# A change to a kernel

A Trainium2 kernel in raw Bass. Each change is traced through the code before it is run; then its result is given, and at the end why.

## The inputs

From the reference program:

~~~python
kernel_name = 'mk_flamingo_gated_d1_seqx_r8_bb7a4f'
~~~

The reference program's inputs, by name, type and shape:

~~~text
x: float32 [16, 128, 256]
ctx_2048: float32 [16, 128, 256]
g_xattn: float32 [1]
g_ffn: float32 [1]
L0_xattn_time_decay: float32 [256]
L0_xattn_time_first: float32 [256]
L0_ffn_gate_w: float32 [16, 256]
L0_ffn_w_gate: float32 [16, 176, 256]
L0_ffn_w_up: float32 [16, 176, 256]
L0_ffn_w_down: float32 [16, 256, 176]
~~~

## The kernel

This version passes the check below.

~~~python
from contextlib import ExitStack
import concourse.bass as bass
from concourse import mybir
F32 = mybir.dt.float32
F32R = mybir.dt.float32r
ALU = mybir.AluOpType
ACT = mybir.ActivationFunctionType
AX = mybir.AxisListType
P = 128
SEQS, STEPS, CH = 16, 128, 256
EXPERTS, FEAT, TOPK = 16, 176, 6
CC = CH // P
TOKENS = SEQS * STEPS
MAIN = 384
TOK = 512
BLOCKS = (TOKENS - TOK) // MAIN + 1
TILES = EXPERTS * FEAT // P
WCOLS = 3 * CH
STAGE = 4
PAD = EXPERTS + 2
EPS = 1e-5
EARLY = 9
EARLY_LN = 5
W_FIRST = 11
RECIPS = 4
def owners(j):
    f0, f1 = j * P, (j + 1) * P
    return [(e, max(f0, e * FEAT) - f0, min(f1, (e + 1) * FEAT) - f0) for e in range(f0 // FEAT, (f1 - 1) // FEAT + 1)]
class Signal:
    def __init__(self, sem, per):
        self.sem, self.per = sem, per
    def at(self, b, k=None):
        return b * self.per + (self.per if k is None else k)
def first(b):
    return isinstance(b, int) and b == 0
def width(b):
    return TOK if isinstance(b, int) and b == BLOCKS - 1 else MAIN
def program(nc, x_tok, x_chan, v_chan, w_all, gate_w, decay_u, gates, out):
    cw_rows = nc.dram_tensor("cw_rows", (BLOCKS, EXPERTS, TOK), F32, kind="Internal").ap()
    with ExitStack() as ctx:
        def sb(name, shape, dt=F32):
            return ctx.enter_context(nc.sbuf_tensor(name, shape, dt))
        def signal(name, per=1):
            return Signal(ctx.enter_context(nc.semaphore(name)), per)
        w_hi = sb("w_hi", [P, TILES, WCOLS], F32R)
        w_lo = sb("w_lo", [P, TILES, WCOLS], F32R)
        w_raw = sb("w_raw", [P, STAGE, WCOLS])
        xk = sb("xk", [P, TOK // STEPS, CH])
        v_a = sb("v_a", [P, CC * TOK])
        x_x1 = sb("x_x1", [P, CC * TOK])
        e1_h = sb("e1_h", [P, CC * TOK])
        b_h = sb("b_h", [P, CC * TOK])
        e2_den = sb("e2_den", [P, CC * TOK])
        num_y = sb("num_y", [P, CC * TOK])
        decay = sb("decay", [P, CC * TOK])
        x1 = sb("x1", [P, CC * TOK])
        h_hi = sb("h_hi", [P, CC, TOK], F32R)
        h_lo = sb("h_lo", [P, CC, TOK], F32R)
        cw_b = sb("cw_b", [P, 2, TOK])
        a32 = sb("a32", [P, 2, TOK])
        a_hi = sb("a_hi", [P, 2, TOK], F32R)
        a_lo = sb("a_lo", [P, 2, TOK], F32R)
        ident = sb("ident", [P, P])
        gw = sb("gw", [P, CC, EXPERTS])
        params = sb("params", [P, 2, CC])
        g_raw = sb("g_raw", [P, 2])
        g_tanh = sb("g_tanh", [P, 2])
        decay_col = sb("decay_col", [P, 2, CC])
        u_min = sb("u_min", [P, CC])
        u_max = sb("u_max", [P, CC])
        c1 = sb("c1", [P, CC])
        minus_half = sb("minus_half", [P, TOK // STEPS])
        carrier = sb("carrier", [P, 1])
        v0 = sb("v0", [P, CC * TOK // STEPS])
        bn = sb("bn", [P, TOK // STEPS, 6])
        mv = sb("mv", [P, TOK // STEPS, 2])
        var_eps = sb("var_eps", [P, TOK // STEPS])
        rs = sb("rs", [P, TOK // STEPS])
        lmax = sb("lmax", [P, TOK // STEPS])
        lsub = sb("lsub", [P, TOK // STEPS, EXPERTS])
        ex = sb("ex", [P, TOK // STEPS, PAD])
        esum = sb("esum", [P, TOK // STEPS])
        rsum = sb("rsum", [P, TOK // STEPS])
        top = sb("top", [P, TOK // STEPS, 8])
        rest = sb("rest", [P, TOK // STEPS, PAD])
        cw = sb("cw", [P, TOK // STEPS, EXPERTS])
        def chan(buf, b):
            return buf[:, 0:CC * width(b)].rearrange("p (c t) -> p c t", c=CC)
        def seqs(buf, b):
            return buf[:, 0:CC * width(b)].rearrange("p (s t) -> p s t", t=STEPS)
        def flat(buf, b):
            return buf[:, 0:CC * width(b)]
        def tokm(buf, b):
            return buf[:, 0:CC * width(b)].rearrange("p (n c) -> p n c", c=CH)
        ps_gate = ctx.enter_context(nc.psum_tensor("ps_gate", [P, 2, TOK], F32))
        ps_up = ctx.enter_context(nc.psum_tensor("ps_up", [P, 2, TOK], F32))
        ps_y = ctx.enter_context(nc.psum_tensor("ps_y", [P, CC, TOK], F32))
        ps_mix = ctx.enter_context(nc.psum_tensor("ps_mix", [P, CC, TOK], F32))
        ps_tok = ps_mix[:, :, :].rearrange("p c (n k) -> p (c n) k", k=CH)
        params_in = signal("params_in")
        w_in = [signal(f"w_in{i}") for i in range(STAGE)]
        w_hi_ready, w_lo_ready = signal("w_hi_ready"), signal("w_lo_ready")
        ident_zero, ident_ready, half_ready = signal("ident_zero"), signal("ident_ready"), signal("half_ready")
        dve_const, act_const, decay_exp, u_ready = (signal("dve_const"), signal("act_const"),
                                                    signal("decay_exp"), signal("u_ready"))
        xk_in, v_in, x_in = signal("xk_in", 16), signal("v_in", 16), signal("x_in", 16)
        k_bn, k_mv, k_eps, k_rs, k_norm = (signal("k_bn"), signal("k_mv"), signal("k_eps"),
                                          signal("k_rs"), signal("k_norm"))
        k_turned, e1_ready, e2_ready = signal("k_turned"), signal("e1_ready"), signal("e2_ready")
        ev_ready, ev2_ready, v0_kept = signal("ev_ready"), signal("ev2_ready"), signal("v0_kept")
        sum_a, sum_b, num_ready, den_ready = (signal("sum_a"), signal("sum_b"), signal("num_ready"),
                                              signal("den_ready"))
        rden_ready, y_ready, y0_ready, x1_new = (signal("rden_ready"), signal("y_ready"), signal("y0_ready"),
                                                 signal("x1_new"))
        x1_turned, h_bn, h_mv, h_eps, h_rs, h_norm = (signal("x1_turned"), signal("h_bn"), signal("h_mv"),
                                                     signal("h_eps"), signal("h_rs"), signal("h_norm"))
        h_turned, h_ready, logits_ready = signal("h_turned"), signal("h_ready"), signal("logits_ready")
        lmax_ready, lsub_ready, ex_ready = signal("lmax_ready"), signal("lsub_ready"), signal("ex_ready")
        esum_ready, rsum_ready, top_ready, top_cut = (signal("esum_ready"), signal("rsum_ready"),
                                                      signal("top_ready"), signal("top_cut"))
        rest_ready, cw_raw, cw_ready = signal("rest_ready"), signal("cw_raw"), signal("cw_ready")
        cw_turned, cw_copied, cw_stored = signal("cw_turned"), signal("cw_copied"), signal("cw_stored", 16)
        h_hi_ready, h_lo_ready, x1_kept = signal("h_hi_ready", CC), signal("h_lo_ready", CC), signal("x1_kept")
        gate_done, up_done, down_done = signal("gate_done", TILES), signal("up_done", TILES), signal("down_done", TILES)
        silu_ready, gu_ready, act_ready = signal("silu_ready", TILES), signal("gu_ready", TILES), signal("act_ready", TILES)
        a_hi_ready, a_lo_ready = signal("a_hi_ready", TILES), signal("a_lo_ready", TILES)
        cw_in = [signal(f"cw_in{i}", 16 * sum(len(owners(j)) for j in range(i, TILES, 2))) for i in range(2)]
        out_ready, stored = signal("out_ready"), signal("stored", 16)
        def cw_arrived(b, j):
            return cw_in[j % 2].at(b, 16 * sum(len(owners(i)) for i in range(j % 2, j + 1, 2)))
        block = ctx.enter_context(nc.Block())
        @block.sync
        def _(sp):
            def load_w(j):
                if j >= STAGE:
                    sp.wait_ge(w_lo_ready.sem, j - STAGE + 1)
                sp.dma_start(w_raw[:, j % STAGE, :], w_all[j]).then_inc(w_in[j % STAGE].sem, 16)
            def store_cw(b):
                sp.wait_ge(cw_copied.sem, cw_copied.at(b))
                sp.dma_start(cw_rows[bass.ds(b, 1), :, 0:width(b)].rearrange("a e t -> (a e) t"),
                             e2_den[0:EXPERTS, 0:width(b)]).then_inc(cw_stored.sem, 16)
            def spread_cw(b, j):
                n = b * TILES + j
                if j == 0:
                    sp.wait_ge(cw_stored.sem, cw_stored.at(b))
                if not (first(b) and j < 2):
                    sp.wait_ge(act_ready.sem, n - 1)
                for e, p0, p1 in owners(j):
                    row = cw_rows[bass.ds(b, 1), e, 0:width(b)]
                    sp.dma_start(cw_b[p0:p1, j % 2, 0:width(b)],
                                 row.broadcast_to([p1 - p0, width(b)])).then_inc(cw_in[j % 2].sem, 16)
            def store_result(b):
                sp.wait_ge(out_ready.sem, out_ready.at(b))
                sp.dma_start(out[:, :, bass.ds(b * MAIN, width(b))], chan(x1, b)).then_inc(stored.sem, 16)
            def tiles(b):
                for j in range(2, TILES):
                    spread_cw(b, j)
                    if first(b) and j - 2 + EARLY + STAGE < TILES:
                        load_w(j - 2 + EARLY + STAGE)
            def through(b):
                tiles(b)
                store_cw(b + 1)
                spread_cw(b + 1, 0)
                spread_cw(b + 1, 1)
                store_result(b)
            sp.dma_start(params[:, :, :], decay_u).then_inc(params_in.sem, 16)
            sp.dma_start(gw[:, :, :], gate_w).then_inc(params_in.sem, 16)
            sp.dma_start(g_raw[:, 0:1], gates[0:1].partition_broadcast(P)).then_inc(params_in.sem, 16)
            sp.dma_start(g_raw[:, 1:2], gates[1:2].partition_broadcast(P)).then_inc(params_in.sem, 16)
            for j in range(W_FIRST):
                load_w(j)
            store_cw(0)
            spread_cw(0, 0)
            spread_cw(0, 1)
            for j in range(W_FIRST, EARLY + STAGE):
                load_w(j)
            through(0)
            with sp.Fori(1, BLOCKS - 2) as b:
                through(b)
            through(BLOCKS - 2)
            tiles(BLOCKS - 1)
            store_result(BLOCKS - 1)
            sp.wait_ge(stored.sem, stored.at(BLOCKS - 1))
        @block.tensor
        def _(pe):
            def product(dst, pairs, start, stop):
                for i, ((s_hi, s_lo), (m_hi, m_lo)) in enumerate(pairs):
                    nc.tensor.matmul(dst, s_hi, m_hi, start=start and i == 0, stop=False)
                    nc.tensor.matmul(dst, s_hi, m_lo, start=False, stop=False)
                    last = nc.tensor.matmul(dst, s_lo, m_hi, start=False, stop=stop and i == len(pairs) - 1)
                return last
            def weights(j, part, c):
                cols = slice(part * CH + c * P, part * CH + (c + 1) * P)
                return w_hi[:, j, cols], w_lo[:, j, cols]
            def turn_k(b):
                pe.wait_ge(k_norm.sem, k_norm.at(b))
                if not first(b):
                    pe.wait_ge(cw_copied.sem, cw_copied.at(b - 1))
                for c in range(CC):
                    for n in range(width(b) // P):
                        mm = nc.tensor.transpose(ps_mix[:, c, n * P:(n + 1) * P], xk[:, n, c * P:(c + 1) * P],
                                                 ident[:, :])
                mm.then_inc(k_turned.sem, 1)
            def turn_x1(b):
                pe.wait_ge(x1_new.sem, x1_new.at(b))
                pe.wait_ge(e2_ready.sem, e2_ready.at(b))
                for n in range(width(b) // P):
                    for c in range(CC):
                        mm = nc.tensor.transpose(ps_tok[:, n, c * P:(c + 1) * P],
                                                 chan(x_x1, b)[:, c, n * P:(n + 1) * P], ident[:, :])
                mm.then_inc(x1_turned.sem, 1)
            def turn_h(b):
                pe.wait_ge(h_norm.sem, h_norm.at(b))
                for c in range(CC):
                    for n in range(width(b) // P):
                        mm = nc.tensor.transpose(ps_mix[:, c, n * P:(n + 1) * P],
                                                 tokm(e1_h, b)[:, n, c * P:(c + 1) * P], ident[:, :])
                mm.then_inc(h_turned.sem, 1)
            def logits(b):
                pe.wait_ge(h_ready.sem, h_ready.at(b))
                for n in range(width(b) // P):
                    for c in range(CC):
                        mm = nc.tensor.matmul(ps_mix[:, 1, n * EXPERTS:(n + 1) * EXPERTS],
                                              chan(b_h, b)[:, c, n * P:(n + 1) * P], gw[:, c, :],
                                              start=(c == 0), stop=(c == CC - 1))
                mm.then_inc(logits_ready.sem, 1)
            def turn_cw(b):
                pe.wait_ge(cw_ready.sem, cw_ready.at(b))
                for n in range(width(b) // P):
                    mm = nc.tensor.transpose(ps_mix[0:EXPERTS, 0, n * P:(n + 1) * P], cw[:, n, :], ident[:, :])
                mm.then_inc(cw_turned.sem, 1)
            def mix(b, slot):
                if slot == 4:
                    turn_k(b)
                if slot == 14:
                    turn_x1(b)
                if slot == 17:
                    turn_h(b)
                if slot == 18:
                    logits(b)
                if slot == 20:
                    turn_cw(b)
            def gate_up(b, j):
                n = b * TILES + j
                h = [(h_hi[:, c, 0:width(b)], h_lo[:, c, 0:width(b)]) for c in range(CC)]
                if first(b):
                    pe.wait_ge(w_lo_ready.sem, j + 1)
                if j == 0:
                    pe.wait_ge(h_lo_ready.sem, h_lo_ready.at(b))
                if not (first(b) and j < 2):
                    pe.wait_ge(silu_ready.sem, n - 1)
                product(ps_gate[:, j % 2, 0:width(b)], [(weights(j, 0, c), h[c]) for c in range(CC)],
                        True, True).then_inc(gate_done.sem, 1)
                if not (first(b) and j < 2):
                    pe.wait_ge(gu_ready.sem, n - 1)
                product(ps_up[:, j % 2, 0:width(b)], [(weights(j, 1, c), h[c]) for c in range(CC)],
                        True, True).then_inc(up_done.sem, 1)
            def down(b, j):
                n = b * TILES + j
                pe.wait_ge(a_lo_ready.sem, n + 1)
                if j == 0 and not first(b):
                    pe.wait_ge(out_ready.sem, out_ready.at(b - 1))
                a = (a_hi[:, j % 2, 0:width(b)], a_lo[:, j % 2, 0:width(b)])
                for c in range(CC):
                    mm = product(ps_y[:, c, 0:width(b)], [(weights(j, 2, c), a)], j == 0, j == TILES - 1)
                mm.then_inc(down_done.sem, 1)
            def tiles(b, ahead):
                for j in range(1, TILES):
                    gate_up(b, j)
                    if j >= 2:
                        down(b, j - 2)
                    if ahead:
                        mix(b + 1, j)
                down(b, TILES - 2)
            def through(b):
                tiles(b, True)
                gate_up(b + 1, 0)
                down(b, TILES - 1)
            pe.wait_ge(ident_ready.sem, 1)
            for slot in range(TILES):
                if slot == 18:
                    pe.wait_ge(params_in.sem, 64)
                if slot == 20:
                    gate_up(0, 0)
                mix(0, slot)
            through(0)
            with pe.Fori(1, BLOCKS - 2) as b:
                through(b)
            through(BLOCKS - 2)
            tiles(BLOCKS - 1, False)
            down(BLOCKS - 1, TILES - 1)
        @block.scalar
        def _(act):
            def load_xk(b):
                n = width(b) // STEPS
                act.dma_start(xk[:, 0:n, :], x_tok[:, bass.ds(b * (MAIN // STEPS), n), :]).then_inc(xk_in.sem, 16)
            def load_v(b):
                act.dma_start(chan(v_a, b), v_chan[:, :, bass.ds(b * MAIN, width(b))]).then_inc(v_in.sem, 16)
            def load_x(b):
                act.dma_start(chan(x_x1, b), x_chan[:, :, bass.ds(b * MAIN, width(b))]).then_inc(x_in.sem, 16)
            def split_w(j):
                act.wait_ge(w_in[j % STAGE].sem, 16 * (j // STAGE + 1))
                nc.scalar.copy(w_hi[:, j, :], w_raw[:, j % STAGE, :]).then_inc(w_hi_ready.sem, 1)
            def exps(b):
                act.wait_ge(k_turned.sem, k_turned.at(b))
                nc.scalar.activation(chan(e1_h, b), ps_mix[:, :, 0:width(b)], ACT.Exp).then_inc(e1_ready.sem, 1)
                if not first(b):
                    act.wait_ge(cw_stored.sem, cw_stored.at(b - 1))
                for c in range(CC):
                    last = nc.scalar.activation(chan(e2_den, b)[:, c, :], ps_mix[:, c, 0:width(b)], ACT.Exp,
                                                bias=u_min[:, c:c + 1])
                last.then_inc(e2_ready.sem, 1)
            def mix(b, slot):
                if slot == 1:
                    if not first(b):
                        act.wait_ge(x1_new.sem, x1_new.at(b - 1))
                    load_xk(b)
                    load_v(b)
                if slot == 4:
                    exps(b)
                if slot == 17:
                    act.wait_ge(h_turned.sem, h_turned.at(b))
                    nc.scalar.copy(chan(b_h, b), ps_mix[:, :, 0:width(b)]).then_inc(h_ready.sem, 1)
                if slot == 18:
                    n = width(b) // STEPS
                    act.wait_ge(lsub_ready.sem, lsub_ready.at(b))
                    nc.scalar.activation(ex[:, 0:n, 0:EXPERTS], lsub[:, 0:n, :], ACT.Exp).then_inc(ex_ready.sem, 1)
                if slot == 20:
                    act.wait_ge(cw_turned.sem, cw_turned.at(b))
                    nc.scalar.copy(e2_den[0:EXPERTS, 0:width(b)],
                                   ps_mix[0:EXPERTS, 0, 0:width(b)]).then_inc(cw_copied.sem, 1)
            def split_h(b):
                if not first(b):
                    act.wait_ge(up_done.sem, up_done.at(b - 1))
                act.wait_ge(h_ready.sem, h_ready.at(b))
                for c in range(CC):
                    nc.scalar.copy(h_hi[:, c, 0:width(b)], chan(b_h, b)[:, c, :]).then_inc(h_hi_ready.sem, 1)
            def keep_x1(b):
                if not first(b):
                    act.wait_ge(stored.sem, stored.at(b - 1))
                act.wait_ge(x1_turned.sem, x1_turned.at(b))
                nc.scalar.copy(flat(x1, b), flat(x_x1, b)).then_inc(x1_kept.sem, 1)
            def tile(b, j):
                n = b * TILES + j
                act.wait_ge(gate_done.sem, n + 1)
                if not (first(b) and j < 2):
                    act.wait_ge(a_lo_ready.sem, n - 1)
                nc.scalar.activation(a32[:, j % 2, 0:width(b)], ps_gate[:, j % 2, 0:width(b)],
                                     ACT.Silu).then_inc(silu_ready.sem, 1)
                if first(b) and j + EARLY < TILES:
                    split_w(j + EARLY)
                if j == TILES - 1 and not (isinstance(b, int) and b == BLOCKS - 1):
                    split_h(b + 1)
                act.wait_ge(act_ready.sem, n + 1)
                if not (first(b) and j < 2):
                    act.wait_ge(down_done.sem, n - 1)
                nc.scalar.copy(a_hi[:, j % 2, 0:width(b)], a32[:, j % 2, 0:width(b)]).then_inc(a_hi_ready.sem, 1)
            def tiles(b, ahead):
                for j in range(1, TILES):
                    tile(b, j)
                    if ahead:
                        mix(b + 1, j)
                    if j == 5:
                        keep_x1(b)
                        if ahead:
                            act.wait_ge(x1_kept.sem, x1_kept.at(b))
                            load_x(b + 1)
            def through(b):
                tiles(b, True)
                tile(b + 1, 0)
            mix(0, 1)
            load_x(0)
            act.wait_ge(params_in.sem, 64)
            nc.scalar.activation(g_tanh[:, :], g_raw[:, :], ACT.Tanh).then_inc(act_const.sem, 1)
            nc.scalar.activation(decay_col[:, 0, :], params[:, 0, :], ACT.Exp).then_inc(decay_exp.sem, 1)
            act.wait_ge(decay_exp.sem, 1)
            nc.scalar.activation(decay_col[:, 1, :], decay_col[:, 0, :], ACT.Exp, scale=-1.0).then_inc(act_const.sem, 1)
            act.wait_ge(u_ready.sem, 2)
            nc.scalar.activation(c1[:, :], u_max[:, :], ACT.Exp, scale=-1.0).then_inc(act_const.sem, 1)
            early = {4: range(0, 7), 17: range(7, 8), 18: range(8, EARLY)}
            for slot in range(2, TILES):
                mix(0, slot)
                if slot == 17:
                    split_h(0)
                for j in early.get(slot, ()):
                    split_w(j)
            tile(0, 0)
            through(0)
            with act.Fori(1, BLOCKS - 2) as b:
                through(b)
            through(BLOCKS - 2)
            tiles(BLOCKS - 1, False)
        @block.gpsimd
        def _(pool):
            def split_w(j):
                pool.wait_ge(w_hi_ready.sem, j + 1)
                nc.gpsimd.tensor_tensor(w_lo[:, j, :], w_raw[:, j % STAGE, :], w_hi[:, j, :].bitcast(F32),
                                        ALU.subtract).then_inc(w_lo_ready.sem, 1)
            def inverse_deviation(b, eps_done, rs_done):
                n = width(b) // STEPS
                pool.wait_ge(eps_done.sem, eps_done.at(b))
                nc.gpsimd.tensor_tensor(rs[:, 0:n], var_eps[:, 0:n], minus_half[:, 0:n], ALU.pow).then_inc(rs_done.sem, 1)
            def weigh_v_new(b):
                pool.wait_ge(v_in.sem, v_in.at(b))
                pool.wait_ge(e2_ready.sem, e2_ready.at(b))
                if not first(b):
                    pool.wait_ge(x1_new.sem, x1_new.at(b - 1))
                nc.gpsimd.tensor_tensor(flat(num_y, b), flat(e2_den, b), flat(v_a, b), ALU.mult).then_inc(ev2_ready.sem, 1)
            def weigh_v(b):
                pool.wait_ge(e1_ready.sem, e1_ready.at(b))
                pool.wait_ge(ev2_ready.sem, ev2_ready.at(b))
                pool.wait_ge(v0_kept.sem, v0_kept.at(b))
                nc.gpsimd.tensor_tensor(flat(v_a, b), flat(e1_h, b), flat(v_a, b), ALU.mult).then_inc(ev_ready.sem, 1)
            def tile(b, j):
                n = b * TILES + j
                pool.wait_ge(a_hi_ready.sem, n + 1)
                nc.gpsimd.tensor_tensor(a_lo[:, j % 2, 0:width(b)], a32[:, j % 2, 0:width(b)],
                                        a_hi[:, j % 2, 0:width(b)].bitcast(F32),
                                        ALU.subtract).then_inc(a_lo_ready.sem, 1)
                if first(b) and j + EARLY < TILES:
                    split_w(j + EARLY)
            def tiles(b, ahead):
                for j in range(1, TILES):
                    if ahead and j == 5:
                        weigh_v_new(b + 1)
                    if ahead and j == 7:
                        weigh_v(b + 1)
                    tile(b, j)
                    if ahead and j == 2:
                        inverse_deviation(b + 1, k_eps, k_rs)
                    if ahead and j == 15:
                        inverse_deviation(b + 1, h_eps, h_rs)
            def through(b):
                tiles(b, True)
                tile(b + 1, 0)
            nc.gpsimd.memset(ident[:, :], 0.0).then_inc(ident_zero.sem, 1)
            pool.wait_ge(ident_zero.sem, 1)
            nc.gpsimd.affine_select(out=ident[:, :], in_=ident[:, :], compare_op=ALU.not_equal, fill=1.0, base=0,
                                    pattern=[[-1, P]], channel_multiplier=1).then_inc(ident_ready.sem, 1)
            nc.gpsimd.memset(minus_half[:, :], -0.5).then_inc(half_ready.sem, 1)
            pool.wait_ge(half_ready.sem, 1)
            inverse_deviation(0, k_eps, k_rs)
            weigh_v_new(0)
            weigh_v(0)
            for j in range(EARLY_LN):
                split_w(j)
            inverse_deviation(0, h_eps, h_rs)
            for j in range(EARLY_LN, EARLY):
                split_w(j)
            tile(0, 0)
            through(0)
            with pool.Fori(1, BLOCKS - 2) as b:
                through(b)
            through(BLOCKS - 2)
            tiles(BLOCKS - 1, False)
        @block.vector
        def _(dve):
            def statistics(b, src, bn_done, mv_done, eps_done):
                n = width(b) // STEPS
                for i in range(n):
                    last = nc.vector.bn_stats(bn[:, i, :], src[:, i, :])
                last.then_inc(bn_done.sem, 1)
                dve.wait_ge(bn_done.sem, bn_done.at(b))
                nc.vector.memset(carrier[:, :], 0.0)
                for i in range(n):
                    last = nc.vector.bn_aggr(mv[:, i, :], bn[:, i, :])
                last.then_inc(mv_done.sem, 1)
                dve.wait_ge(mv_done.sem, mv_done.at(b))
                nc.vector.tensor_scalar(var_eps[:, 0:n], mv[:, 0:n, 1], EPS, None, ALU.add).then_inc(eps_done.sem, 1)
            def normalise(b, dst, src, rs_done, norm_done):
                n = width(b) // STEPS
                dve.wait_ge(rs_done.sem, rs_done.at(b))
                for i in range(n):
                    last = nc.vector.tensor_scalar(dst[:, i, :], src[:, i, :], mv[:, i, 0:1], rs[:, i:i + 1],
                                                   ALU.subtract, ALU.mult)
                last.then_inc(norm_done.sem, 1)
            def decayed_sums(b, dst, src, done):
                nc.vector.tensor_tensor_scan(flat(dst, b), decay[:, TOK - width(b):TOK + width(b)], flat(src, b),
                                             0.0, ALU.mult, ALU.add).then_inc(done.sem, 1)
            def add_sums(b, dst, sums, done):
                n = width(b) // STEPS
                for c in range(CC):
                    s = slice(c * n, (c + 1) * n)
                    last = nc.vector.scalar_tensor_tensor(seqs(dst, b)[:, s, 1:STEPS], seqs(sums, b)[:, s, 0:STEPS - 1],
                                                          c1[:, c:c + 1], seqs(dst, b)[:, s, 1:STEPS], ALU.mult, ALU.add)
                last.then_inc(done.sem, 1)
            def route(b):
                n = width(b) // STEPS
                dve.wait_ge(ex_ready.sem, ex_ready.at(b))
                nc.vector.tensor_reduce(esum[:, 0:n], ex[:, 0:n, 0:EXPERTS], AX.X, ALU.add).then_inc(esum_ready.sem, 1)
                for i in range(n):
                    last = nc.vector.max(top[:, i, :], ex[:, i, :])
                last.then_inc(top_ready.sem, 1)
                dve.wait_ge(top_ready.sem, top_ready.at(b))
                nc.vector.memset(top[:, 0:n, TOPK:8], -1.0).then_inc(top_cut.sem, 1)
                dve.wait_ge(top_cut.sem, top_cut.at(b))
                dve.wait_ge(esum_ready.sem, esum_ready.at(b))
                nc.vector.reciprocal(rsum[:, 0:n], esum[:, 0:n]).then_inc(rsum_ready.sem, 1)
                for i in range(n):
                    last = nc.vector.match_replace(rest[:, i, :], top[:, i, :], ex[:, i, :], 0.0)
                last.then_inc(rest_ready.sem, 1)
                dve.wait_ge(rest_ready.sem, rest_ready.at(b))
                nc.vector.tensor_tensor(cw[:, 0:n, :], ex[:, 0:n, 0:EXPERTS], rest[:, 0:n, 0:EXPERTS],
                                        ALU.subtract).then_inc(cw_raw.sem, 1)
                dve.wait_ge(cw_raw.sem, cw_raw.at(b))
                dve.wait_ge(rsum_ready.sem, rsum_ready.at(b))
                nc.vector.tensor_tensor(cw[:, 0:n, :], cw[:, 0:n, :],
                                        rsum[:, 0:n].unsqueeze(2).to_broadcast([P, n, EXPERTS]),
                                        ALU.mult).then_inc(cw_ready.sem, 1)
            def mix(b, slot):
                n = width(b) // STEPS
                if slot == 2:
                    dve.wait_ge(xk_in.sem, xk_in.at(b))
                    statistics(b, xk, k_bn, k_mv, k_eps)
                if slot == 3:
                    normalise(b, xk, xk, k_rs, k_norm)
                if slot == 5:
                    dve.wait_ge(v_in.sem, v_in.at(b))
                    nc.vector.tensor_copy(v0[:, 0:CC * n], seqs(v_a, b)[:, :, 0]).then_inc(v0_kept.sem, 1)
                    dve.wait_ge(e1_ready.sem, e1_ready.at(b))
                    decayed_sums(b, b_h, e1_h, sum_b)
                if slot == 7:
                    dve.wait_ge(sum_b.sem, sum_b.at(b))
                    dve.wait_ge(ev2_ready.sem, ev2_ready.at(b))
                    add_sums(b, e2_den, b_h, den_ready)
                if 7 <= slot < 7 + RECIPS:
                    if slot == 7:
                        dve.wait_ge(den_ready.sem, den_ready.at(b))
                    s = slice(CC * n * (slot - 7) // RECIPS, CC * n * (slot - 6) // RECIPS)
                    ins = nc.vector.reciprocal(seqs(e2_den, b)[:, s, 1:STEPS], seqs(e2_den, b)[:, s, 1:STEPS])
                    if slot == 6 + RECIPS:
                        ins.then_inc(rden_ready.sem, 1)
                if slot == 11:
                    dve.wait_ge(ev_ready.sem, ev_ready.at(b))
                    decayed_sums(b, v_a, v_a, sum_a)
                    dve.wait_ge(sum_a.sem, sum_a.at(b))
                    add_sums(b, num_y, v_a, num_ready)
                if slot == 12:
                    dve.wait_ge(rden_ready.sem, rden_ready.at(b))
                    dve.wait_ge(num_ready.sem, num_ready.at(b))
                    nc.vector.tensor_tensor(seqs(num_y, b)[:, :, 1:STEPS], seqs(num_y, b)[:, :, 1:STEPS],
                                            seqs(e2_den, b)[:, :, 1:STEPS], ALU.mult).then_inc(y_ready.sem, 1)
                    nc.vector.tensor_copy(seqs(num_y, b)[:, :, 0], v0[:, 0:CC * n]).then_inc(y0_ready.sem, 1)
                if slot == 13:
                    dve.wait_ge(y_ready.sem, y_ready.at(b))
                    dve.wait_ge(y0_ready.sem, y0_ready.at(b))
                    dve.wait_ge(x_in.sem, x_in.at(b))
                    nc.vector.scalar_tensor_tensor(flat(x_x1, b), flat(num_y, b), g_tanh[:, 0:1], flat(x_x1, b),
                                                   ALU.mult, ALU.add).then_inc(x1_new.sem, 1)
                if slot == 15:
                    dve.wait_ge(x1_turned.sem, x1_turned.at(b))
                    statistics(b, ps_tok, h_bn, h_mv, h_eps)
                if slot == 16:
                    normalise(b, tokm(e1_h, b), ps_tok, h_rs, h_norm)
                if slot == 18:
                    dve.wait_ge(logits_ready.sem, logits_ready.at(b))
                    rows = ps_mix[:, 1, 0:n * EXPERTS].rearrange("p (n e) -> p n e", n=n)
                    nc.vector.tensor_reduce(lmax[:, 0:n], rows, AX.X, ALU.max).then_inc(lmax_ready.sem, 1)
                    dve.wait_ge(lmax_ready.sem, lmax_ready.at(b))
                    nc.vector.tensor_tensor(lsub[:, 0:n, :], rows,
                                            lmax[:, 0:n].unsqueeze(2).to_broadcast([P, n, EXPERTS]),
                                            ALU.subtract).then_inc(lsub_ready.sem, 1)
                if slot == 19:
                    route(b)
            def split_h(b):
                for c in range(CC):
                    dve.wait_ge(h_hi_ready.sem, h_hi_ready.at(b, c + 1))
                    nc.vector.tensor_tensor(h_lo[:, c, 0:width(b)], chan(b_h, b)[:, c, :],
                                            h_hi[:, c, 0:width(b)].bitcast(F32),
                                            ALU.subtract).then_inc(h_lo_ready.sem, 1)
            def result(b):
                dve.wait_ge(down_done.sem, down_done.at(b))
                dve.wait_ge(x1_kept.sem, x1_kept.at(b))
                nc.vector.scalar_tensor_tensor(chan(x1, b), ps_y[:, :, 0:width(b)], g_tanh[:, 1:2], chan(x1, b),
                                               ALU.mult, ALU.add).then_inc(out_ready.sem, 1)
            def tile(b, j):
                n = b * TILES + j
                a = a32[:, j % 2, 0:width(b)]
                dve.wait_ge(silu_ready.sem, n + 1)
                dve.wait_ge(up_done.sem, n + 1)
                nc.vector.tensor_tensor(a, a, ps_up[:, j % 2, 0:width(b)], ALU.mult).then_inc(gu_ready.sem, 1)
                dve.wait_ge(gu_ready.sem, n + 1)
                dve.wait_ge(cw_in[j % 2].sem, cw_arrived(b, j))
                nc.vector.tensor_tensor(a, a, cw_b[:, j % 2, 0:width(b)], ALU.mult).then_inc(act_ready.sem, 1)
            def tiles(b, ahead):
                for j in range(1, TILES):
                    tile(b, j)
                    if ahead:
                        mix(b + 1, j)
                if ahead:
                    split_h(b + 1)
            def through(b):
                tiles(b, True)
                tile(b + 1, 0)
                result(b)
            nc.vector.memset(decay[:, :], 0.0).then_inc(dve_const.sem, 1)
            nc.vector.memset(ex[:, :, EXPERTS:PAD], -1.0).then_inc(dve_const.sem, 1)
            dve.wait_ge(params_in.sem, 64)
            nc.vector.tensor_scalar(u_min[:, :], params[:, 1, :], 0.0, None, ALU.min).then_inc(u_ready.sem, 1)
            nc.vector.tensor_scalar(u_max[:, :], params[:, 1, :], 0.0, None, ALU.max).then_inc(u_ready.sem, 1)
            mix(0, 2)
            mix(0, 3)
            dve.wait_ge(act_const.sem, 3)
            dve.wait_ge(dve_const.sem, 2)
            for c in range(CC):
                part = decay[:, c * TOK:(c + 1) * TOK].rearrange("p (s t) -> p s t", t=STEPS)[:, :, 1:STEPS]
                nc.vector.tensor_scalar(part, part, decay_col[:, 1, c:c + 1], None, ALU.add).then_inc(dve_const.sem, 1)
            dve.wait_ge(dve_const.sem, 2 + CC)
            for slot in range(4, TILES):
                mix(0, slot)
                if slot == 17:
                    split_h(0)
            tile(0, 0)
            through(0)
            with dve.Fori(1, BLOCKS - 2) as b:
                through(b)
            through(BLOCKS - 2)
            tiles(BLOCKS - 1, False)
            result(BLOCKS - 1)
def kernel(x, ctx_2048, g_xattn, g_ffn, L0_xattn_time_decay, L0_xattn_time_first,
           L0_ffn_gate_w, L0_ffn_w_gate, L0_ffn_w_up, L0_ffn_w_down):
    import numpy as np
    import concourse.bacc as bacc
    from concourse.bass_utils import run_bass_kernel_spmd
    def chan_major(a):
        return np.ascontiguousarray(np.asarray(a).reshape(TOKENS, CC, P).transpose(2, 1, 0))
    def row_tiles(a):
        return a.reshape(TILES, P, CC, P).transpose(0, 3, 2, 1).reshape(TILES, P, CH)
    w_gate, w_up, w_down = np.asarray(L0_ffn_w_gate), np.asarray(L0_ffn_w_up), np.asarray(L0_ffn_w_down)
    arrays = {
        "x_tok": np.ascontiguousarray(np.asarray(x).transpose(1, 0, 2)),
        "x_chan": chan_major(x),
        "v_chan": chan_major(ctx_2048),
        "w_all": np.ascontiguousarray(np.concatenate(
            [row_tiles(w_gate), row_tiles(w_up), w_down.transpose(0, 2, 1).reshape(TILES, P, CH)], axis=2)),
        "gate_w": np.ascontiguousarray(np.asarray(L0_ffn_gate_w).reshape(EXPERTS, CC, P).transpose(2, 1, 0)),
        "decay_u": np.ascontiguousarray(np.stack(
            [np.asarray(L0_xattn_time_decay), np.asarray(L0_xattn_time_first)]).reshape(2, CC, P).transpose(2, 0, 1)),
        "gates": np.concatenate([np.asarray(g_xattn), np.asarray(g_ffn)]),
    }
    nc = bacc.Bacc("TRN2", target_bir_lowering=False, num_devices=1)
    args = [nc.dram_tensor(name, a.shape, mybir.dt.from_np(a.dtype), kind="ExternalInput").ap()
            for name, a in arrays.items()]
    out = nc.dram_tensor("out", (P, CC, TOKENS), F32, kind="ExternalOutput").ap()
    program(nc, *args, out)
    r = run_bass_kernel_spmd(nc, [arrays], core_ids=[0])
    return np.ascontiguousarray(r.results[0]["out"].transpose(2, 1, 0)).reshape(SEQS, STEPS, CH)
~~~

## The check

Each version is built for the chip and then run in the instruction-level simulator with its race detector on. The run must end, and the outputs must be finite and agree with the reference within bounds. A version can fail by a data race, a semaphore race, a deadlock, NaN or inf, wrong values, a read of memory that it has not written, or a refusal by the build. The simulator fills memory that was never written with NaN and refuses most reads of bytes that still belong to an earlier tile. The race detector takes semaphore waits and drains, with what follows from them, as order. Queue order serves between TensorE's matmuls and transposes, except in the row-tile case below; on another engine it does not order a compute instruction's write after an earlier compute instruction's read, whatever the distance. It also counts as data races, when nothing orders them, two engines on one PSUM bank and 32-partition quadrant, reads included; two matmuls from different row tiles of one tiling mode into one bank and quadrant; and two Pool instructions in which different Q7 cores both read or both write the same 16 partitions, the cores being counted from each operand's start partition. A wait on an engine's compute instruction covers its earlier compute instructions. Most reads of SBUF or PSUM bytes last written under another tensor's name are refused, padding included.

## Change 1, to the kernel above

~~~diff
--- before.py
+++ after.py
@@ -31,6 +31,13 @@
         self.sem, self.per = sem, per
     def at(self, b, k=None):
         return b * self.per + (self.per if k is None else k)
+class SeqSignal(Signal):
+    def __init__(self, sem):
+        super().__init__(sem, MAIN // STEPS)
+    def at(self, b, k=None):
+        return b * self.per + (width(b) // STEPS if k is None else k)
+def bank_mates(b, i):
+    return min(width(b) // STEPS, i // 2 * 2 + 2)
 def first(b):
     return isinstance(b, int) and b == 0
 def width(b):
@@ -42,6 +49,8 @@
             return ctx.enter_context(nc.sbuf_tensor(name, shape, dt))
         def signal(name, per=1):
             return Signal(ctx.enter_context(nc.semaphore(name)), per)
+        def seq_signal(name):
+            return SeqSignal(ctx.enter_context(nc.semaphore(name)))
         w_hi = sb("w_hi", [P, TILES, WCOLS], F32R)
         w_lo = sb("w_lo", [P, TILES, WCOLS], F32R)
         w_raw = sb("w_raw", [P, STAGE, WCOLS])
@@ -105,15 +114,15 @@
                                                     signal("decay_exp"), signal("u_ready"))
         xk_in, v_in, x_in = signal("xk_in", 16), signal("v_in", 16), signal("x_in", 16)
         k_bn, k_mv, k_eps, k_rs, k_norm = (signal("k_bn"), signal("k_mv"), signal("k_eps"),
-                                          signal("k_rs"), signal("k_norm"))
+                                          signal("k_rs"), seq_signal("k_norm"))
         k_turned, e1_ready, e2_ready = signal("k_turned"), signal("e1_ready"), signal("e2_ready")
         ev_ready, ev2_ready, v0_kept = signal("ev_ready"), signal("ev2_ready"), signal("v0_kept")
         sum_a, sum_b, num_ready, den_ready = (signal("sum_a"), signal("sum_b"), signal("num_ready"),
                                               signal("den_ready"))
         rden_ready, y_ready, y0_ready, x1_new = (signal("rden_ready"), signal("y_ready"), signal("y0_ready"),
-                                                 signal("x1_new"))
-        x1_turned, h_bn, h_mv, h_eps, h_rs, h_norm = (signal("x1_turned"), signal("h_bn"), signal("h_mv"),
-                                                     signal("h_eps"), signal("h_rs"), signal("h_norm"))
+                                                 seq_signal("x1_new"))
+        x1_turned, h_bn, h_mv, h_eps, h_rs, h_norm = (seq_signal("x1_turned"), signal("h_bn"), signal("h_mv"),
+                                                     signal("h_eps"), signal("h_rs"), seq_signal("h_norm"))
         h_turned, h_ready, logits_ready = signal("h_turned"), signal("h_ready"), signal("logits_ready")
         lmax_ready, lsub_ready, ex_ready = signal("lmax_ready"), signal("lsub_ready"), signal("ex_ready")
         esum_ready, rsum_ready, top_ready, top_cut = (signal("esum_ready"), signal("rsum_ready"),
@@ -193,27 +202,27 @@
                 cols = slice(part * CH + c * P, part * CH + (c + 1) * P)
                 return w_hi[:, j, cols], w_lo[:, j, cols]
             def turn_k(b):
-                pe.wait_ge(k_norm.sem, k_norm.at(b))
                 if not first(b):
                     pe.wait_ge(cw_copied.sem, cw_copied.at(b - 1))
-                for c in range(CC):
-                    for n in range(width(b) // P):
+                for n in range(width(b) // P):
+                    pe.wait_ge(k_norm.sem, k_norm.at(b, n + 1))
+                    for c in range(CC):
                         mm = nc.tensor.transpose(ps_mix[:, c, n * P:(n + 1) * P], xk[:, n, c * P:(c + 1) * P],
                                                  ident[:, :])
                 mm.then_inc(k_turned.sem, 1)
             def turn_x1(b):
-                pe.wait_ge(x1_new.sem, x1_new.at(b))
                 pe.wait_ge(e2_ready.sem, e2_ready.at(b))
                 for n in range(width(b) // P):
+                    pe.wait_ge(x1_new.sem, x1_new.at(b, n + 1))
                     for c in range(CC):
                         mm = nc.tensor.transpose(ps_tok[:, n, c * P:(c + 1) * P],
                                                  chan(x_x1, b)[:, c, n * P:(n + 1) * P], ident[:, :])
-                mm.then_inc(x1_turned.sem, 1)
+                    mm.then_inc(x1_turned.sem, 1)
             def turn_h(b):
-                pe.wait_ge(h_norm.sem, h_norm.at(b))
-                for c in range(CC):
-                    for n in range(width(b) // P):
-                        mm = nc.tensor.transpose(ps_mix[:, c, n * P:(n + 1) * P],
+                for n in range(width(b) // P):
+                    pe.wait_ge(h_norm.sem, h_norm.at(b, bank_mates(b, n)))
+                    for c in range(CC):
+                        mm = nc.tensor.transpose(ps_tok[:, n, c * P:(c + 1) * P],
                                                  tokm(e1_h, b)[:, n, c * P:(c + 1) * P], ident[:, :])
                 mm.then_inc(h_turned.sem, 1)
             def logits(b):
@@ -320,7 +329,9 @@
                     exps(b)
                 if slot == 17:
                     act.wait_ge(h_turned.sem, h_turned.at(b))
-                    nc.scalar.copy(chan(b_h, b), ps_mix[:, :, 0:width(b)]).then_inc(h_ready.sem, 1)
+                    n = width(b) // STEPS
+                    nc.scalar.copy(chan(b_h, b).rearrange("p c (n t) -> p c n t", t=STEPS),
+                                   ps_tok[:, 0:n, :].rearrange("p n (c t) -> p c n t", c=CC)).then_inc(h_ready.sem, 1)
                 if slot == 18:
                     n = width(b) // STEPS
                     act.wait_ge(lsub_ready.sem, lsub_ready.at(b))
@@ -407,10 +418,9 @@
                     pool.wait_ge(x1_new.sem, x1_new.at(b - 1))
                 nc.gpsimd.tensor_tensor(flat(num_y, b), flat(e2_den, b), flat(v_a, b), ALU.mult).then_inc(ev2_ready.sem, 1)
             def weigh_v(b):
-                pool.wait_ge(e1_ready.sem, e1_ready.at(b))
-                pool.wait_ge(ev2_ready.sem, ev2_ready.at(b))
-                pool.wait_ge(v0_kept.sem, v0_kept.at(b))
-                nc.gpsimd.tensor_tensor(flat(v_a, b), flat(e1_h, b), flat(v_a, b), ALU.mult).then_inc(ev_ready.sem, 1)
+                pool.wait_ge(v_in.sem, v_in.at(b))
+                pool.wait_ge(sum_b.sem, sum_b.at(b))
+                nc.gpsimd.tensor_tensor(flat(e1_h, b), flat(e1_h, b), flat(v_a, b), ALU.mult).then_inc(ev_ready.sem, 1)
             def tile(b, j):
                 n = b * TILES + j
                 pool.wait_ge(a_hi_ready.sem, n + 1)
@@ -455,9 +465,10 @@
             tiles(BLOCKS - 1, False)
         @block.vector
         def _(dve):
-            def statistics(b, src, bn_done, mv_done, eps_done):
+            def statistics(b, src, arrived, bn_done, mv_done, eps_done):
                 n = width(b) // STEPS
                 for i in range(n):
+                    dve.wait_ge(arrived.sem, arrived.at(b, bank_mates(b, i)) if arrived is x1_turned else arrived.at(b))
                     last = nc.vector.bn_stats(bn[:, i, :], src[:, i, :])
                 last.then_inc(bn_done.sem, 1)
                 dve.wait_ge(bn_done.sem, bn_done.at(b))
@@ -471,9 +482,8 @@
                 n = width(b) // STEPS
                 dve.wait_ge(rs_done.sem, rs_done.at(b))
                 for i in range(n):
-                    last = nc.vector.tensor_scalar(dst[:, i, :], src[:, i, :], mv[:, i, 0:1], rs[:, i:i + 1],
-                                                   ALU.subtract, ALU.mult)
-                last.then_inc(norm_done.sem, 1)
+                    nc.vector.tensor_scalar(dst[:, i, :], src[:, i, :], mv[:, i, 0:1], rs[:, i:i + 1],
+                                            ALU.subtract, ALU.mult).then_inc(norm_done.sem, 1)
             def decayed_sums(b, dst, src, done):
                 nc.vector.tensor_tensor_scan(flat(dst, b), decay[:, TOK - width(b):TOK + width(b)], flat(src, b),
                                              0.0, ALU.mult, ALU.add).then_inc(done.sem, 1)
@@ -510,8 +520,7 @@
             def mix(b, slot):
                 n = width(b) // STEPS
                 if slot == 2:
-                    dve.wait_ge(xk_in.sem, xk_in.at(b))
-                    statistics(b, xk, k_bn, k_mv, k_eps)
+                    statistics(b, xk, xk_in, k_bn, k_mv, k_eps)
                 if slot == 3:
                     normalise(b, xk, xk, k_rs, k_norm)
                 if slot == 5:
@@ -532,7 +541,9 @@
                         ins.then_inc(rden_ready.sem, 1)
                 if slot == 11:
                     dve.wait_ge(ev_ready.sem, ev_ready.at(b))
-                    decayed_sums(b, v_a, v_a, sum_a)
+                    dve.wait_ge(v0_kept.sem, v0_kept.at(b))
+                    dve.wait_ge(ev2_ready.sem, ev2_ready.at(b))
+                    decayed_sums(b, v_a, e1_h, sum_a)
                     dve.wait_ge(sum_a.sem, sum_a.at(b))
                     add_sums(b, num_y, v_a, num_ready)
                 if slot == 12:
@@ -545,11 +556,12 @@
                     dve.wait_ge(y_ready.sem, y_ready.at(b))
                     dve.wait_ge(y0_ready.sem, y0_ready.at(b))
                     dve.wait_ge(x_in.sem, x_in.at(b))
-                    nc.vector.scalar_tensor_tensor(flat(x_x1, b), flat(num_y, b), g_tanh[:, 0:1], flat(x_x1, b),
-                                                   ALU.mult, ALU.add).then_inc(x1_new.sem, 1)
+                    for i in range(n):
+                        t = slice(i * STEPS, (i + 1) * STEPS)
+                        nc.vector.scalar_tensor_tensor(chan(x_x1, b)[:, :, t], chan(num_y, b)[:, :, t], g_tanh[:, 0:1],
+                                                       chan(x_x1, b)[:, :, t], ALU.mult, ALU.add).then_inc(x1_new.sem, 1)
                 if slot == 15:
-                    dve.wait_ge(x1_turned.sem, x1_turned.at(b))
-                    statistics(b, ps_tok, h_bn, h_mv, h_eps)
+                    statistics(b, ps_tok, x1_turned, h_bn, h_mv, h_eps)
                 if slot == 16:
                     normalise(b, tokm(e1_h, b), ps_tok, h_rs, h_norm)
                 if slot == 18:
@@ -595,10 +607,10 @@
                 result(b)
             nc.vector.memset(decay[:, :], 0.0).then_inc(dve_const.sem, 1)
             nc.vector.memset(ex[:, :, EXPERTS:PAD], -1.0).then_inc(dve_const.sem, 1)
+            mix(0, 2)
             dve.wait_ge(params_in.sem, 64)
             nc.vector.tensor_scalar(u_min[:, :], params[:, 1, :], 0.0, None, ALU.min).then_inc(u_ready.sem, 1)
             nc.vector.tensor_scalar(u_max[:, :], params[:, 1, :], 0.0, None, ALU.max).then_inc(u_ready.sem, 1)
-            mix(0, 2)
             mix(0, 3)
             dve.wait_ge(act_const.sem, 3)
             dve.wait_ge(dve_const.sem, 2)
~~~

### Trace

1. The hunks, in order.
- `SeqSignal` (3 per block, `width(b)//STEPS` by default) and `bank_mates` are added, with the helper `seq_signal`.
- `k_norm`, `x1_new`, `x1_turned` and `h_norm` become per-sequence semaphores.
- `turn_k` and `turn_x1` wait per sequence. `turn_x1` also increments per sequence. `turn_h` waits by bank and writes `ps_tok[:, n, ...]` instead of `ps_mix[:, c, ...]`.
- ACT slot 17 copies `ps_tok` into `b_h` through a 4-D view.
- Pool `weigh_v` writes `e1_h` in place of `v_a`, and waits on `v_in` and `sum_b`.
- `statistics` takes `arrived`. `normalise` increments per sequence.
- Slot 11 scans `e1_h` into `v_a` with two more waits. Slot 13 splits the x1 update by sequence. Slots 2 and 15 pass the new argument.
- `mix(0, 2)` moves ahead of the `params_in` wait.

2. Counts. BLOCKS = (2048-512)//384+1 = 5, and the widths are 384 for blocks 0 to 3 and 512 for block 4. `at(b)` gives 3, 6, 9, 12, then 12+4 = 16. The increments are 3 per block and 4 in the last: 3, 6, 9, 12, 16. In `Fori(1, BLOCKS - 2)` b is 1 and 2, and `b + 1` is symbolic with width 384, so it adds 3. `through(3)` reaches block 4 with an int, giving width 512. The `at(b - 1)` waits in ACT `mix` and `weigh_v_new` give 12 for b = 4, which is all of block 3. `keep_x1(4)` waits for `x1_turned` at 16, and PE raises it 3·4+4 = 16 times. Each semaphore has one incrementing engine, so no foreign increment can meet a wait.

3. `turn_k`. PE waits `cw_copied.at(b - 1)`, then `k_norm.at(b, n + 1)` before reading `xk[:, n, ...]`. The normalise of sequence n+1 writes other columns of `xk`. Does anyone still use `ps_mix`? The copy behind `cw_copied` follows `cw_ready`, which follows the DVE reads of `rows`. During `turn_k`, DVE touches only `xk`, in SBUF. ACT starts on `k_turned`, raised by the last transpose. The Trainium skill's tensor engine page says matmuls complete in program order, so that covers them all.

4. `load_xk(b)` overwrites `xk` after `x1_new.at(b - 1)`, the full count. That follows `e1_ready(b-1)`, hence `k_turned(b-1)`, so the transposes have read `xk`. Closed.

5. The x1 update. `chan(x_x1, b)[:, :, t]` is [128, 2, 128], as are the `num_y` operands. `chan` and `seqs` name the same flat order, c·width + s·128 + t, so the split computes the old values. PE reads sequence n of both channel halves after `x1_new.at(b, n + 1)`, and DVE is then writing other columns. `num_y` is rewritten by Pool for the next block only after the full count.

6. PSUM banks in `turn_x1` and `statistics`. `ps_tok` is "(c n) k" with k = 256, so sequences 0 and 1 are bank 0 of `ps_mix`, and 2 and 3 are bank 1. Can DVE read a bank that PE still writes? `bank_mates` for width 384 gives 2, 2, 3, and for 512 gives 2, 2, 4, 4. DVE reads sequence 0 after both transposes into bank 0 are complete, while PE writes bank 1. With width 512, sequence 2 waits for count 4. The Trainium skill's PSUM page demands separation by bank × quadrant, and this provides it. ACT's earlier reads of both banks are closed by `e2_ready`.

7. `turn_h`. It writes bank 0 for n = 0, 1 after `h_norm.at(b, 2)`. At that count DVE has finished its reads of sequences 0 and 1, and the `bn_stats` before them. DVE then reads only bank 1. PE enters bank 1 at count 3 (width 384) or 4 (width 512), when all normalise reads are complete. `e1_h` sequence n is written by then as well, and later normalise writes fall on other 256-column pieces.

8. Layout of the copy. `ps_tok[:, n, c*P:(c+1)*P]` holds channel half c of sequence n. The source view "p n (c t) -> p c n t" has steps 128, 256, 1 and shape [128, 2, 3, 128]. The destination has the same shape with b_h index c·384 + n·128 + t, which is `chan`. For width 512 n is 4. Every column read was written by `turn_h`. It is one partition dim and three free dims, within the four step/count pairs the SBUF page describes. ACT may read PSUM. `logits` overwrites bank 1 only after `h_ready`, which this copy increments.

9. Pool `weigh_v`: `flat(e1_h, b), flat(e1_h, b), flat(v_a, b)`. The dropped `e1_ready` wait is carried by `sum_b`, since the scan raising it comes after `dve.wait_ge(e1_ready.sem, ...)`. The scan has also finished reading `e1_h`. `v_a` comes from the DMA, covered by `v_in`. Pool no longer writes `v_a`, so its missing `v0_kept` and `ev2_ready` waits leave nothing open here. Both Pool operations start at partition 0, so each core keeps its own partitions.

10. Slot 11 now writes `v_a` from `e1_h`. Its earlier readers are the Pool product (`ev_ready`), `weigh_v_new` (`ev2_ready`) and the DVE copy into `v0` (`v0_kept`). All three are waited for. `add_sums` uses `v_a` after `sum_a`, and Pool's `num_y` is covered by `ev2_ready`. Normalise at slot 16 overwrites `e1_h` after `sum_a`. `exps` of the next block writes `e1_h` after `k_turned`, later in PE order than `turn_h`. The next `load_v` waits for the full `x1_new`, after the `v_a` reads.

11. Can the later Pool wait close a cycle? Pool at j = 7 needs `sum_b(b+1)`, raised in DVE slot 5 after `tile(b, 5)`. That needs ACT slot 4 and Pool's tiles up to about 3, which Pool has passed. At the start Pool raises `k_rs` and `ev2_ready` first, then waits for `sum_b(0)`. DVE reaches slot 5 from `k_rs`, the ACT constants and `e1_ready(0)`. ACT raises `e1_ready(0)` in `exps(0)`, before the `split_w` calls that need Pool's `w_lo`. No cycle.

12. `bn`, `mv`, `rs`, `var_eps`. The h `bn_stats` overwrites `bn` after the k `mv_done` wait. `bn_aggr` overwrites `mv` after a `bn_done` wait, which covers the earlier normalise reads. Pool overwrites `rs` after `eps_done`, later than those reads. Normalise waits `rs_done`, so Pool has finished with `var_eps` before the next write. `xk` in place is ordered after `bn_stats` by `bn_done`.

13. The moved `mix(0, 2)` needs `xk_in`, whose DMA ACT issues first in `mix(0, 1)`. It uses neither `params` nor `u_min`. ACT's wait for `u_ready` is merely met later. The repeated `xk_in.at(b)` waits add nothing harmful.

14. `b_h` reuse: the next scan follows `e1_ready(b+1)`, through `k_turned` and the complete `k_norm(b+1)`. DVE issues that normalise after `split_h(b)`, and PE issues `turn_k` after `logits(b)`, so both old readers are covered.

15. No fault is found. The riskiest new access is the PE write of `ps_tok` bank 0 in `turn_h` while DVE still normalises bank 1. It is closed by `pe.wait_ge(h_norm.sem, h_norm.at(b, bank_mates(b, n)))`. Next is the scan over `v_a`, closed by the waits on `ev_ready`, `v0_kept` and `ev2_ready`. The forecast is a pass.

Verdict before the run: it passes the check (chance of passing: 93 in 100).

### Result

The version passed the check.

## Why change 1 passed

A near version failed with a data race:

~~~text
PsumBankConflict: PSUM bank conflict (core 0): DVE READ(ps_mix) and the earlier PE WRITE(ps_mix) both use PSUM bank 6, partitions 0-31, and nothing orders them: the earlier instruction is PE instruction #10 and engine DVE is only synchronized with PE instructions through #8.
Prior Instruction I-500 :  PE Matmult out=[dt.float32@ps_mix_set+384:[[1024, 128], [1, 128]]] in=[dt.float32@ident_set:[[128, 128], [1, 128]], dt.float32@x_x1_set+512:[[1024, 128], [1, 128]]] start_tensor_calc=True stop_tensor_calc=True is_transpose=True tile_size=(128, 128) tile_position=(0, 0)  update:S[x1_turned]++1
[cut]
~~~

From that version to this one:

~~~diff
--- before.py
+++ after.py
@@ -37,4 +37,6 @@
     def at(self, b, k=None):
         return b * self.per + (width(b) // STEPS if k is None else k)
+def bank_mates(b, i):
+    return min(width(b) // STEPS, i // 2 * 2 + 2)
 def first(b):
     return isinstance(b, int) and b == 0
@@ -219,5 +221,5 @@
             def turn_h(b):
                 for n in range(width(b) // P):
-                    pe.wait_ge(h_norm.sem, h_norm.at(b, n + 1))
+                    pe.wait_ge(h_norm.sem, h_norm.at(b, bank_mates(b, n)))
                     for c in range(CC):
                         mm = nc.tensor.transpose(ps_tok[:, n, c * P:(c + 1) * P],
@@ -467,5 +469,5 @@
                 n = width(b) // STEPS
                 for i in range(n):
-                    dve.wait_ge(arrived.sem, arrived.at(b, i + 1) if arrived is x1_turned else arrived.at(b))
+                    dve.wait_ge(arrived.sem, arrived.at(b, bank_mates(b, i)) if arrived is x1_turned else arrived.at(b))
                     last = nc.vector.bn_stats(bn[:, i, :], src[:, i, :])
                 last.then_inc(bn_done.sem, 1)
~~~

The place most easily broken is the early DVE read of the turned x1. Sequences 0 and 1 share one `ps_mix` bank in `ps_tok`, at columns 0 to 511, while `turn_x1` now signals after each sequence.

The near version waited `arrived.at(b, i + 1)`. At count 1 for block 0, `bn_stats` may read sequence 0 while PE writes sequence 1. The message names PE #10, with `ps_mix_set+384`, which is sequence 1, channel half 1 (256 + 128). Six `turn_k` transposes and two for sequence 0 make #8, the last one DVE had synchronized with.

The passing line asks for `arrived.at(b, bank_mates(b, i))`. Its relative counts are 2, 2, 3 at width 384 and 2, 2, 4, 4 at width 512, so no PE write to that bank is outstanding.

`turn_h` applies the same rule in reverse: PE enters a bank only when the normalise reads of all its sequences are complete. What the old wait there would do alone is not run.

The deciding rule is separation by bank and quadrant, not by address. It comes from the PSUM skill page, and the message agrees. The kernel before the change signalled `x1_turned` once, after the last transpose, which protected both banks.

The trace in hindsight. Step 6 decided it; step 7 covers the reverse direction.

Step 3 is false in "DVE touches only `xk`, in SBUF": DVE's `tile` also reads `ps_up` in PSUM, a different tensor's banks.

Step 6's "both transposes into bank 0" should be four: two sequences by two channel halves.

Step 14's "both old readers" omits ACT's `h_hi` copies. DVE's `split_h` waits `h_hi_ready`, so they are ordered too.

The pass settles, for the checker, the bank waits, the moved Pool product and the start order. It settles nothing about the chip.

To carry over. When a whole-block signal between PE and another engine is split per piece, map each piece to its PSUM bank and quadrant and make every wait that keeps the two engines apart in a bank and quadrant cover all pieces in that bank and quadrant, in both directions. A wait that guards only an SBUF operand, as `k_norm` and `x1_new` do in `turn_k` and `turn_x1`, may stay per piece.
